# A change to a kernel

A Trainium2 kernel in raw Bass. Each change is traced through the code before it is run; then its result is given, and at the end why.

## The inputs

The reference program's inputs, by name, type and shape:

~~~text
x: float32 [32, 128, 256]
ctx_1024: float32 [32, 128, 256]
g_xattn: float32 [1]
g_ffn: float32 [1]
L0_xattn_Wi: float32 [256, 256]
L0_xattn_bi: float32 [256]
L0_xattn_Wg: float32 [256, 256]
L0_xattn_bg: float32 [256]
L0_xattn_A: float32 [256, 256]
L0_xattn_Bm: float32 [256, 256]
L0_xattn_Wo: float32 [256, 256]
L0_xattn_bo: float32 [256]
L0_xattn_decay: float32 [1, 16, 1]
L0_ffn_W1: float32 [1024, 256]
L0_ffn_b1: float32 [1024]
L0_ffn_W2: float32 [256, 1024]
L0_ffn_b2: float32 [256]
~~~

## The kernel

This version passes the check below. Parts that the changes do not touch are left out, as marked.

~~~python
import concourse.bass as bass
from concourse import mybir
from contextlib import ExitStack
def build(nc, x_in, x_rows_in, ctx_in, wsq_in, w1_in, w2_in, cols_in, rows_in, out):
    f32 = mybir.dt.float32
    f32r = mybir.dt.float32r
    f16 = mybir.dt.float16
    bf16 = mybir.dt.bfloat16
    i32 = mybir.dt.int32
    ALU = mybir.AluOpType
    ACT = mybir.ActivationFunctionType
    AX = mybir.AxisListType
    P = 128
    NC, _, TILES, D = x_in.shape
    K = D // P
    B = ctx_in.shape[3]
    T = ctx_in.shape[4]
    N = B * T
    F = w1_in.shape[2] // P
    PAIRS = F // 2
# ... lines 21 to 23 left out
    HIDDEN_SCALE = 2.0 ** -5
# ... lines 25 to 35 left out
    with ctx:
# ... lines 37 to 41 left out
        wg_hi, wg_lo = sb("wg_hi", [P, K, D], f32r), sb("wg_lo", [P, K, D], f32r)
# ... lines 43 to 47 left out
        wo_hi, wo_lo = sb("wo_hi", [P, K, D], f16), sb("wo_lo", [P, K, D], f16)
        w1_raw, w2_raw = sb("w1_raw", [P, K, F * P]), sb("w2_raw", [P, F, D])
        w1_q, w2_q = sb("w1_q", [P, K, F * P], bf16), sb("w2_q", [P, F, D], bf16)
        side = sb("side", [P, 2 * F * D], bf16)
# ... lines 52 to 54 left out
        bo_g, b2_g = sb("bo_g", [P, D]), sb("b2_g", [P, D])
        b1_s = sb("b1_s", [P, F])
        ident = sb("ident", [P, P])
        ones = sb("ones", [P, P])
        idle = sb("idle", [P, D], bf16)
        minus_half, eps = sb("minus_half", [P, TILES]), sb("eps", [P, TILES])
# ... lines 61 to 71 left out
        gpart = sb("gpart", [P, 2])
# ... lines 73 to 84 left out
        x_res = sb("x_res", [P, 2, TILES, D])
# ... lines 86 to 95 left out
        inp = sb("inp", [P, 2, K, N])
        inp_hi, inp_lo = sb("inp_hi", [P, K, N], f32r), sb("inp_lo", [P, K, N], f32r)
# ... lines 98 to 105 left out
        x1 = sb("x1", [P, 3, TILES, D])
        st2, mv2 = sb("st2", [P, TILES, 6]), sb("mv2", [P, TILES, 2])
        ve2, rs2 = sb("ve2", [P, TILES]), sb("rs2", [P, TILES])
# ... lines 109 to 118 left out
        ret_ps, inp_ps = bank("ret_ps"), bank("inp_ps")
        hid_ps = [bank("hid_ps0"), bank("hid_ps1")]
        y_ps, att_ps = bank("y_ps"), bank("att_ps")
# ... lines 122 to 125 left out
        x_res_in = [sem("x_res_in0"), sem("x_res_in1")]
        cx_in = [sem("cx_in0"), sem("cx_in1")]
        stored = [sem("stored0"), sem("stored1")]
        const_set = sem("const_set")
        idle_set = sem("idle_set")
        dve_prep = sem("dve_prep")
        act_prep = sem("act_prep")
        pool_prep = sem("pool_prep")
        pe_prep = sem("pe_prep")
# ... lines 135 to 138 left out
        ret_set = sem("ret_set")
# ... lines 140 to 144 left out
        inp_sum, inp_set, inp_hi_set, inp_lo_set = sem("inp_sum"), sem("inp_set"), sem("inp_hi_set"), sem("inp_lo_set")
        gate_sum, gate_set = sem("gate_sum"), sem("gate_set")
# ... lines 147 to 151 left out
        bo_added = [sem("bo_added0"), sem("bo_added1")]
        b2_added = [sem("b2_added0"), sem("b2_added1")]
        stats2, mean2, vare2, rstd2, xh2_set = (sem(n) for n in ("stats2", "mean2", "vare2", "rstd2", "xh2_set"))
# ... lines 155 to 166 left out
        def plus(q, d):
            return (q[0], q[1] + d)
        def upto(q, per=1, k=None):
            return number(q) * per + (per if k is None else k)
        def fed(q, j):
            return upto(q, T, j + 1) - 1
        def landed(q):
            return q[0] * 16 + (q[1] // 2 + 1) * 16
        def exists(q):
            return not isinstance(q[0], int) or 0 <= q[1] < NC
        def run(body, first=None):
            for n in range(NC):
                if n == 0 and first:
                    first()
                else:
                    body((0, n))
        def stages(c):
# ... lines 184 to 193 stand in the diff
        def rows_of(t):
            return slice(t * P, (t + 1) * P)
        def quarter(w, n):
            size = F * D // QUARTERS
            return w[:, :, :].rearrange("p k n -> p (k n)")[:, n * size:(n + 1) * size]
        def side_of(n):
            size = F * D // QUARTERS
            return side[:, n * size:(n + 1) * size]
        def step_cols(j):
            return slice(j * B, (j + 1) * B)
# ... lines 204 to 215 stand in the diff
        def _(sp):
            def load_norm(q):
                if exists(plus(q, -2)):
# ... lines 219 to 231 left out
            def store(q):
                sp.wait_ge(*((x1_added[q[1] % 2], landed(q)) if q[1] < NC - 3 else (y_set, upto(q))))
                sp.dma_start(out[number(q)], y[:, q[1] % 2, :, :]).then_inc(stored[q[1] % 2], 16)
            def body(c):
                norm, project, chain, attend, ffn = stages(c)
                if norm:
                    load_norm(norm)
                if chain:
                    if exists(plus(chain, -2)):
                        sp.wait_ge(x1_set, upto(plus(chain, -2)))
# ... lines 242 to 254 left out
        def _(pool):
# ... lines 256 to 267 left out
            def rstd1_of(q):
                pool.wait_ge(mean1, upto(q))
                nc.gpsimd.tensor_tensor(ve1[:, :], mv1[:, :, 1], eps[:, :], ALU.add).then_inc(vare1, 1)
                pool.wait_ge(vare1, upto(q))
                if exists(plus(q, -1)):
                    pool.wait_ge(xh1_set, upto(plus(q, -1)))
                nc.gpsimd.tensor_tensor(rs1[:, :], ve1[:, :], minus_half[:, :], ALU.pow).then_inc(rstd1, 1)
            def shift1_of(q):
                nc.gpsimd.tensor_tensor(off1[:, :], mv1[:, :, 0], minus_one[:, :], ALU.mult).then_inc(negated1, 1)
                pool.wait_ge(negated1, upto(q) - (1 if q is NEXT_CHUNK else 2))
                pool.wait_ge(rstd1, upto(q))
                nc.gpsimd.tensor_tensor(shift1[:, :], off1[:, :], rs1[:, :], ALU.mult).then_inc(shifted1, 1)
# ... lines 280 to 296 left out
            def bound_of(q):
# ... lines 298 to 308 left out
            def scales_of(q):
                par = q[1] % 2
# ... lines 311 to 315 left out
            def add_x1(q):
                pool.wait_ge(y_set, upto(q))
                pool.wait_ge(b2_added[q[1] % 2], landed(q))
                pool.dma_start(y[:, q[1] % 2, :, :], x1[:, q[1] % 3, :, :],
                               accum_op=ALU.add).then_inc(x1_added[q[1] % 2], 16)
# ... lines 321 to 323 left out
            pool.wait_ge(dve_prep, done["inv"])
# ... lines 325 to 331 left out
            shift1_of(NEXT_CHUNK)
            growth()
            bound_of(CHUNK)
            bound_of(NEXT_CHUNK)
# ... lines 336 to 379 stand in the diff
                pool.wait_ge(end_vare, t + 1)
                nc.gpsimd.tensor_tensor(rs2[:, t:t + 1], ve2[:, t:t + 1], minus_half[:, t:t + 1],
                                        ALU.pow).then_inc(end_rstd, 1)
                pool.wait_ge(end_xh, t + 1)
                pool.dma_start(x1[:, LAST[1] % 3, t, :], b2_g[:, :], accum_op=ALU.add).then_inc(end_b2[t], 16)
        @block.scalar
        def _(act):
# ... lines 387 to 389 left out
            act.wait_ge(const_set, 4)
            nc.scalar.activation(unused[:, :], ones[:, 0:1], ACT.Sigmoid)
            act.wait_ge(cols_in_s, 16)
            nc.scalar.activation(gates[:, :], cols[:, C_GX:C_GX + 2], ACT.Tanh).then_inc(act_prep, 1)
            def carry(q):
                act.wait_ge(r_set, upto(q))
                nc.scalar.copy(cx2[:, :, :, 0], r[:, :, :, T]).then_inc(r_carried, 1)
            def square(q):
                act.wait_ge(cx_in[q[1] % 2], landed(q))
                if exists(plus(q, -1)):
                    act.wait_ge(r_set, upto(plus(q, -1)))
                if exists(plus(q, -2)):
                    act.wait_ge(parted, upto(plus(q, -2)))
                nc.scalar.activation(cx2[:, :, :, 1:T + 1], cx[:, q[1] % 2, :, :, :], ACT.Square,
                                     accum_out=sq_sum[:, q[1] % 2:q[1] % 2 + 1]).then_inc(squared, 1)
# ... lines 405 to 425 stand in the diff
                    nc.scalar.copy(bias_bound[:, :], inp_ps[:, 1:2]).then_inc(act_prep, 1)
                    act.wait_ge(act_prep, adone["bias_bound"])
                nc.scalar.activation(inp_bound[:, :], inp_ps[:, 0:1], ACT.Identity,
                                     bias=bias_bound[:, :]).then_inc(bound_set, 1)
            def gate_out(q):
                par = q[1] % 2
                act.wait_ge(gate_sum, upto(q))
                for m in range(K):
                    last = nc.scalar.activation(gate[:, par, m, :], ret_ps[:, m * N:(m + 1) * N], ACT.Sigmoid,
                                                bias=cols[:, C_BG + m:C_BG + m + 1],
                                                scale=inv_unit[:, par:par + 1] if exists(plus(q, -1)) else 1.0)
                last.then_inc(gate_set, 1)
            def rest_high(q):
                act.wait_ge(rest_set, 1)
                nc.scalar.copy(rest_hi[:, :, :], rest[:, :, :]).then_inc(rest_hi_set, 1)
            def norm_apply(q):
                act.wait_ge(shifted1, upto(q) - (1 if q is NEXT_CHUNK else 2))
                act.wait_ge(xh1_t, upto(plus(q, -1)))
                act.wait_ge(x_norm_in[q[1] % 2], landed(q))
                for t in range(TILES):
                    last = nc.scalar.activation(xh1[:, t, :], x_norm[:, q[1] % 2, t, :], ACT.Identity,
                                                bias=shift1[:, t:t + 1], scale=rs1[:, t:t + 1])
                last.then_inc(xh1_set, 1)
            def state_high(q):
                act.wait_ge(state_set, upto(q, T))
                nc.scalar.mul(s_hi[:, :, :], state[:, q[1] % 2, :, :], OUT_SCALE).then_inc(s_hi_set, 1)
            def normed_high(q):
                act.wait_ge(xh2_t, upto(q))
                nc.scalar.mul(xt_hi[:, q[1] % 2, :, :], att_ps[:, :].rearrange("p (k n) -> p k n", k=K), S_X).then_inc(xt_hi_set, 1)
            def hidden(q, p):
# ... lines 456 to 460 left out
                for u in range(2):
                    last = nc.scalar.activation(hid[:, p % 2, u, :], hid_ps[p % 2][:, u * N:(u + 1) * N], ACT.Relu,
                                                bias=b1_s[:, 2 * p + u:2 * p + u + 1], scale=HIDDEN_SCALE)
                last.then_inc(hid_set, 1)
            def hidden_high(q, p):
                act.wait_ge(hid_set, upto(q, PAIRS, p + 1))
                nc.scalar.copy(h_hi[:, 2 * p:2 * p + 2, :], hid[:, p % 2, :, :]).then_inc(h_hi_set, 1)
            def y_out(q):
                if exists(plus(q, -2)):
                    act.wait_ge(stored[q[1] % 2], landed(plus(q, -2)))
                act.wait_ge(y_sum, upto(q))
                nc.scalar.mul(y[:, q[1] % 2, :, :], y_ps[:, :].rearrange("p (t d) -> p t d", t=TILES),
                              gate_sc[:, 1:2]).then_inc(y_set, 1)
            def tanh_step(q, j):
                act.wait_ge(step_sum, upto(q, T, j + 1))
                nc.scalar.activation(state[:, q[1] % 2, :, step_cols(j)],
                                     pre_ps[q[1] % 2][:, :].rearrange("p (k n) -> p k n", k=K)[:, :, step_cols(j)],
                                     ACT.Tanh, scale=tanh_unit[:, q[1] % 2:q[1] % 2 + 1] if exists(plus(q, -1)) else I_CH
                                     ).then_inc(state_set, 1)
# ... lines 480 to 486 left out
            def scaled_high(high, weight, by):
                act.wait_ge(wsq_in_s[weight], 16)
                nc.scalar.mul(high[:, :, :], wsq[weight][:, :, :], by).then_inc(act_prep, 1)
            def side_sign(n):
                w, piece = n // QUARTERS, n % QUARTERS
                act.wait_ge(dve_prep, done["thr"])
# ... lines 493 to 499 stand in the diff
            gate_out((0, 0))
            act.wait_ge(pool_prep, pdone["s_a"])
# ... lines 502 to 505 left out
            act.wait_ge(act_prep, adone["gates"])
            act.wait_ge(rows_in_s, 16)
            nc.scalar.mul(b2_g[:, :], rows[:, 1, :], gates[:, 1:2])
            nc.scalar.mul(bo_g[:, :], rows[:, 0, :], gates[:, 0:1]).then_inc(act_prep, 1)
            def end_state_high(t):
                act.wait_ge(state_set, upto(LAST, T, (t + 1) * (T // TILES)))
                nc.scalar.mul(s_hi[:, :, rows_of(t)], state[:, PAR, :, rows_of(t)], OUT_SCALE).then_inc(end_s_hi, 1)
# ... lines 513 to 516 left out
            def end_hidden(t, h):
                act.wait_ge(end_hid_sum, 2 * t + h + 1)
                if t == 0:
                    act.wait_ge(h_lo_set, upto(NEXT, PAIRS, PAIRS - 1 + h))
# ... lines 521 to 523 left out
                for u in range(4):
                    last = nc.scalar.activation(whole[:, u * P:(u + 1) * P], hid_ps[h][:, u * P:(u + 1) * P], ACT.Relu,
                                                bias=b1_s[:, 4 * h + u:4 * h + u + 1], scale=HIDDEN_SCALE)
# ... lines 527 to 530 left out
            def first():
# ... lines 532 to 534 left out
                tanh_step(CHUNK, 1)
                half_sum(1)
                tanh_step(CHUNK, 2)
                bound_out(NEXT_CHUNK)
# ... lines 539 to 545 stand in the diff
                half_sum(3).then_inc(act_prep, 1)
                tanh_step(CHUNK, 5)
                gate_out(NEXT_CHUNK)
                tanh_step(CHUNK, 6)
                tanh_step(CHUNK, 7)
                carry(NEXT_CHUNK)
# ... lines 552 to 588 stand in the diff
                hidden(NEXT, p)
                hidden_high(NEXT, p)
# ... lines 591 to 600 left out
        def _(dve):
            def prep(name, ins):
                ins.then_inc(dve_prep, 1)
                dve.wait_ge(dve_prep, done[name])
            def norm_stats(q):
                dve.wait_ge(x_norm_in[q[1] % 2], landed(q))
                for t in range(TILES):
                    last = nc.vector.bn_stats(st1[:, t, :], x_norm[:, q[1] % 2, t, :])
                last.then_inc(stats1, 1)
                dve.wait_ge(stats1, upto(q))
            def norm_mean(q):
                for t in range(TILES):
                    last = nc.vector.bn_aggr(mv1[:, t, :], st1[:, t, :])
                last.then_inc(mean1, 1)
            def norm_apply(q):
# ... lines 616 to 622 left out
            def scan(q):
# ... lines 624 to 630 left out
            def retain(q):
                dve.wait_ge(xh1_t, upto(q))
                dve.wait_ge(r_set, upto(q))
                nc.vector.tensor_tensor(ret[:, :, :].rearrange("p k (b t) -> p k b t", t=T),
                                        ret_ps[:, :].rearrange("p (k b t) -> p k b t", k=K, t=T),
                                        r[:, :, :, 1:T + 1], ALU.mult).then_inc(ret_set, 1)
            def inp_low(q):
                dve.wait_ge(inp_hi_set, upto(q))
                nc.vector.tensor_tensor(inp_lo[:, :, :], inp[:, q[1] % 2, :, :], inp_hi[:, :, :].bitcast(f32),
                                        ALU.subtract).then_inc(inp_lo_set, 1)
# ... lines 641 to 649 left out
            def gated_state(q, j):
                par = q[1] % 2
                if j == 0:
                    before = state[:, 1 - par, :, step_cols(T - 1)]
                    if exists(plus(q, -1)):
                        dve.wait_ge(state_set, upto(plus(q, -1), T))
                    else:
                        dve.wait_ge(const_set, 4)
                else:
                    before = state[:, par, :, step_cols(j - 1)]
                    dve.wait_ge(state_set, upto(q, T, j))
# ... lines 661 to 667 stand in the diff
                    if j == 0:
                        dve.wait_ge(gate_set, upto(q))
                    dve.wait_ge(mix_set, upto(plus(q, -1), T, j + 1))
# ... lines 671 to 681 left out
            def unit_of(q):
                par = q[1] % 2
# ... lines 684 to 687 left out
                nc.vector.reciprocal(unit[:, par:par + 1], inv_unit[:, par:par + 1]).then_inc(unit_set, 1)
            def state_low(q):
                dve.wait_ge(s_hi_set, upto(q))
                nc.vector.scalar_tensor_tensor(out=s_lo[:, :, :], in0=state[:, q[1] % 2, :, :], scalar=OUT_SCALE,
                                               in1=s_hi[:, :, :], op0=ALU.mult, op1=ALU.subtract).then_inc(s_lo_set, 1)
            def residual(q):
                par = q[1] % 2
# ... lines 695 to 701 left out
            def x1_stats(q):
                dve.wait_ge(x1_set, upto(q))
                for t in range(TILES):
                    last = nc.vector.bn_stats(st2[:, t, :], x1[:, q[1] % 3, t, :])
                last.then_inc(stats2, 1)
                dve.wait_ge(stats2, upto(q))
            def x1_mean(q):
                for t in range(TILES):
                    last = nc.vector.bn_aggr(mv2[:, t, :], st2[:, t, :])
                last.then_inc(mean2, 1)
            def x1_apply(q):
                dve.wait_ge(rstd2, upto(q))
                for t in range(TILES):
                    last = nc.vector.tensor_scalar(xh2[:, t, :], x1[:, q[1] % 3, t, :], mv2[:, t, 0:1], rs2[:, t:t + 1],
                                                   ALU.subtract, ALU.mult)
                last.then_inc(xh2_set, 1)
            def normed_low(q):
                dve.wait_ge(xt_hi_set, upto(q))
                nc.vector.scalar_tensor_tensor(out=xt_lo[:, q[1] % 2, :, :], in0=att_ps[:, :].rearrange("p (k n) -> p k n", k=K),
                                               scalar=S_X, in1=xt_hi[:, q[1] % 2, :, :],
                                               op0=ALU.mult, op1=ALU.subtract).then_inc(xt_lo_set, 1)
            def hidden_low(q, p):
                dve.wait_ge(h_hi_set, upto(q, PAIRS, p + 1))
                nc.vector.tensor_tensor(h_lo[:, 2 * p:2 * p + 2, :], hid[:, p % 2, :, :],
                                        h_hi[:, 2 * p:2 * p + 2, :], ALU.subtract).then_inc(h_lo_set, 1)
            def finish(q):
# ... lines 728 to 734 left out
            def end_state_low(t):
                dve.wait_ge(end_s_hi, t + 1)
                nc.vector.scalar_tensor_tensor(out=s_lo[:, :, rows_of(t)], in0=state[:, PAR, :, rows_of(t)],
                                               scalar=OUT_SCALE, in1=s_hi[:, :, rows_of(t)],
                                               op0=ALU.mult, op1=ALU.subtract).then_inc(end_s_lo, 1)
            def end_residual(t):
# ... lines 741 to 831 left out
                prep("gates_out", nc.vector.tensor_scalar(b1_s[:, :], cols[:, C_B1:C_B1 + F], S_H, None, ALU.mult))
            def sums_of_partition():
                dve.wait_ge(act_prep, adone["sums"])
                prep("gpart", nc.vector.tensor_reduce(gpart[:, :], gsum[:, :].rearrange("p (w h) -> p w h", w=2),
                                                                  AX.X, ALU.add))
# ... lines 837 to 841 left out
            def ternary(n):
                w, piece = n // QUARTERS, n % QUARTERS
                raw = quarter((w1_raw, w2_raw)[w], piece)
                dve.wait_ge(act_prep, adone[f"side{n}"])
                nc.vector.scalar_tensor_tensor(out=quarter((w1_q, w2_q)[w], piece), in0=raw, scalar=thr[:, w:w + 1],
                                               in1=side_of(n), op0=ALU.is_gt, op1=ALU.min).then_inc(dve_prep, 1)
            def first():
# ... lines 849 to 858 left out
                dve.wait_ge(act_prep, adone["c"])
# ... lines 860 to 866 left out
                scaled_low("wo", wo_hi, wo_lo, WO, S_WO)
                threshold()
                gated_state(CHUNK, 7)
                dve.wait_ge(pool_prep, pdone["sc"])
# ... lines 871 to 933 stand in the diff
            hidden_low(NEXT, 0)
            end_residual(1)
            hidden_low(NEXT, 1)
# ... lines 937 to 949 left out
        def _(pe):
# ... lines 951 to 960 left out
            def normed_t(q):
# ... lines 962 to 967 left out
            def high_terms(ps, w_hi, w_lo, v_hi, start=True):
# ... lines 969 to 975 left out
            def low_terms(ps, w_hi, v_lo, stop=True):
                for m in range(K):
                    cut = slice(m * P, (m + 1) * P)
                    for k in range(K):
                        last = nc.tensor.matmul(ps[:, m * N:(m + 1) * N], w_hi[:, k, cut], v_lo[:, k, :],
                                                start=False, stop=stop and k == K - 1, skip_group_check=True)
# ... lines 982 to 988 stand in the diff
            def inp_product(q, m):
                if m == 0:
                    pe.wait_ge(ret_set, upto(q))
                    if exists(plus(q, -1)):
                        pe.wait_ge(bound_set, number(q))
# ... lines 994 to 1004 stand in the diff
                if m == 0 and exists(plus(q, -2)):
                    pe.wait_ge(state_set, upto(plus(q, -2), T))
                high, low = (c_hi, c_lo) if exists(plus(q, -1)) else (bm_hi, bm_lo)
                parts(lambda m: pre_ps[q[1] % 2][:, m * N:(m + 1) * N], high, low, inp_hi, inp_lo,
                      start=True, stop=False, blocks=(m,))
# ... lines 1010 to 1014 left out
            def step(q, j):
# ... lines 1016 to 1023 left out
                for m in range(K):
                    for k in range(K):
                        last = nc.tensor.matmul(pre_ps[q[1] % 2][:, m * N + j * B:m * N + (j + 1) * B],
                                                a_hi[:, k, m * P:(m + 1) * P], m_lo[:, k, :],
                                                start=False, stop=k == K - 1, skip_group_check=True)
                last.then_inc(step_sum, 1)
# ... lines 1030 to 1035 stand in the diff
                    last = nc.tensor.matmul(att_ps[:, t * D:(t + 1) * D], s[:, k, cut], w[:, k, :],
                                            start=n == 0, stop=n == len(terms) - 1)
                if t == TILES - 1:
                    last.then_inc(att_sum, 1)
            def x1_t(q):
                pe.wait_ge(xh2_set, upto(q))
                for t in range(TILES):
                    for k in range(K):
                        last = nc.tensor.transpose(att_ps[:, k * N + t * P:k * N + (t + 1) * P],
                                                   xh2[:, t, k * P:(k + 1) * P], ident[:, :])
                last.then_inc(xh2_t, 1)
# ... lines 1047 to 1052 stand in the diff
                    pe.wait_ge(hid_set, upto(plus(q, -1), PAIRS, PAIRS + p - 1))
                par = q[1] % 2
# ... lines 1055 to 1060 left out
                last.then_inc(hid_sum, 1)
            def y_product(q, f):
# ... lines 1063 to 1068 stand in the diff
                                                start=f == 0 and t == 0 and h is h_hi,
                                                stop=f == F - 1 and h is h_lo, skip_group_check=True)
                if f == F - 1:
                    last.then_inc(y_sum, 1)
            def end_output(t):
# ... lines 1074 to 1086 left out
            def end_hidden_product(t, h):
                pe.wait_ge(end_xt_lo, t + 1)
                if t == 0:
                    pe.wait_ge(hid_set, upto(NEXT, PAIRS, PAIRS - 1 + h))
# ... lines 1091 to 1109 left out
            def keep_warm(n):
                for _ in range(n):
                    nc.tensor.matmul(hid_ps[1][:, 0:D], idle[:, 0:P], idle[:, :], start=True, stop=True)
# ... lines 1113 to 1116 left out
            pe.wait_ge(const_set, 5)
# ... lines 1118 to 1122 left out
            pe.wait_ge(dve_prep, done["mx"])
            nc.tensor.transpose(att_ps[0:3, 0:P], mx[:, :], ident[:, :]).then_inc(pe_prep, 1)
            keep_warm(WARM["mx"])
            pe.wait_ge(dve_prep, done["mx_d"])
# ... lines 1127 to 1133 stand in the diff
            from_inp((0, 0), 1)
            keep_warm(WARM["rest"])
            pe.wait_ge(dve_prep, done["aw_lo"])
            from_rest((0, 0)).then_inc(step_sum, 1)
            def first():
                pe.wait_ge(dve_prep, done["a_lo"])
# ... lines 1140 to 1144 left out
                bound_product(NEXT_CHUNK)
                step(CHUNK, 3)
                inp_product(NEXT_CHUNK, 0)
# ... lines 1148 to 1158 stand in the diff
                pe.wait_ge(dve_prep, done["c_lo"])
                from_inp(NEXT_CHUNK, 0)
                from_inp(NEXT_CHUNK, 1)
                step(CHUNK, 7)
# ... lines 1163 to 1207 stand in the diff
            end_output(1)
            hidden_product(NEXT, 2)
# ... lines 1210 to 1226 left out
def kernel(x, ctx_1024, g_xattn, g_ffn, L0_xattn_Wi, L0_xattn_bi, L0_xattn_Wg, L0_xattn_bg, L0_xattn_A,
# ... lines 1228 to 1231 left out
    P, T = 128, 8
    x, ctx = np.asarray(x), np.asarray(ctx_1024)
    B, S, D = x.shape
    NC, K, TILES = S // T, D // P, T * B // P
# ... lines 1236 to 1257 left out
    args.append(nc.dram_tensor("y_out", (NC, P, TILES, D), mybir.dt.float32, kind="ExternalOutput").ap())
# ... lines 1259 to 1261 left out
~~~

## The check

Each version is built for the chip and then run in the instruction-level simulator with its race detector on. The run must end, and the outputs must be finite and agree with the reference within bounds. A version can fail by a data race, a semaphore race, a deadlock, NaN or inf, wrong values, a read of memory that it has not written, or a refusal by the build. The simulator fills memory that was never written with NaN and refuses most reads of bytes that still belong to an earlier tile.

## Change 1, to the kernel above

~~~diff
--- before.py
+++ after.py
@@ -184,10 +184,8 @@
             if not isinstance(c[0], int):
                 return plus(c, 2), plus(c, 1), c, plus(c, -1), plus(c, -2)
             return tuple(plus(c, d) if exists(plus(c, d)) else None for d in (2, 1, 0, -1, -2))
-        SIGN_AT = {(1, 0): 0, (1, 1): 2, (1, 2): 1, (1, 4): 3, (1, 6): 4, (1, 7): 5, (2, 1): 6, (2, 3): 7}
-        TERNARY_AT = {(1, 1): 0, (1, 3): 2, (1, 5): 1, (1, 7): 3, (2, 0): 4, (2, 1): 5, (2, 3): 6, (2, 5): 7}
+        TERNARY_ORDER = (0, 2, 1, 3, 4, 5, 6, 7)
         CHUNK, NEXT_CHUNK, THIRD = (0, 0), (0, 1), (0, 2)
-        HIDDEN_SLOTS = (0, 1, 2, 5)
         LAST, NEXT = (0, NC - 1), (0, NC - 2)
         PAR = (NC - 1) % 2
         END_ATT, END_T, END_Y = (ret_ps, att_ps), (inp_ps, pre_ps[1 - PAR]), (inp_ps, ret_ps)
@@ -204,12 +202,12 @@
         QUARTERS = 4
         PREP = ["zero", "keep", "mx", "mx_t", "mx_d", "bound", "top", "inv", "s_ch", "bm_lo", "aw_lo",
                 "a_lo", "tops_raw", "tops", "c_lo", "gpart", "wo_lo", "gmean", "thr", "gates_out"]
-        PREP += [f"ternary{n}" for n in TERNARY_AT.values()]
+        PREP += [f"ternary{n}" for n in TERNARY_ORDER]
         done = {name: n + 1 for n, name in enumerate(PREP)}
         APREP = ["gates", "wg", "bm", "aw", "a", "bo_b2", "bias_bound", "wo", "c", "sums"]
         PPREP = ["wg_lo", "s_a", "sc"]
         pdone = {name: n + 1 for n, name in enumerate(PPREP)}
-        APREP += [f"side{n}" for n in SIGN_AT.values()]
+        APREP += [f"side{n}" for n in TERNARY_ORDER]
         adone = {name: n + 1 for n, name in enumerate(APREP)}
         block = ctx.enter_context(nc.Block())
         @block.sync
@@ -336,44 +334,47 @@
             pool.wait_ge(wsq_in_s[WA], 16)
             pool.wait_ge(bm_again, 16)
             pool.dma_start(c_sum[:, :, :], wsq[WA][:, :, :], accum_op=ALU.add).then_inc(c_added, 16)
+            def rstd2_of(q):
+                pool.wait_ge(mean2, upto(q))
+                nc.gpsimd.tensor_tensor(ve2[:, :], mv2[:, :, 1], eps[:, :], ALU.add).then_inc(vare2, 1)
+                pool.wait_ge(vare2, upto(q))
+                nc.gpsimd.tensor_tensor(rs2[:, :], ve2[:, :], minus_half[:, :], ALU.pow).then_inc(rstd2, 1)
+            def add_b2(q):
+                pool.wait_ge(const_set, 5)
+                pool.wait_ge(xh2_set, upto(q))
+                pool.dma_start(x1[:, q[1] % 3, :, :], b2_g[:, :].unsqueeze(1).to_broadcast([P, TILES, D]),
+                               accum_op=ALU.add).then_inc(b2_added[q[1] % 2], 16)
+            def add_bo(q):
+                if q == CHUNK:
+                    pool.wait_ge(act_prep, adone["bo_b2"])
+                pool.wait_ge(x_res_in[q[1] % 2], landed(q))
+                pool.dma_start(x_res[:, q[1] % 2, :, :], bo_g[:, :].unsqueeze(1).to_broadcast([P, TILES, D]),
+                               accum_op=ALU.add).then_inc(bo_added[q[1] % 2], 16)
+            def first():
+                scales_of(NEXT_CHUNK)
+                rstd1_of(THIRD)
+                add_bo(CHUNK)
+                bound_of(THIRD)
             def body(c):
                 norm, project, chain, attend, ffn = stages(c)
-                peeled = c[1] if isinstance(c[0], int) else None
+                peeled = c[1]
+                if peeled == NC - 1:
+                    add_bo(LAST)
                 if project:
                     scales_of(project)
                 if norm:
                     rstd1_of(norm)
-                    if peeled != 0:
-                        shift1_of(norm)
-                    if not attend:
-                        bound_of(norm)
+                    shift1_of(norm)
                 if exists(plus(c, -3)):
                     add_x1(plus(c, -3))
-                if peeled == NC - 1:
-                    pool.wait_ge(x_res_in[PAR], landed(LAST))
-                    pool.dma_start(x_res[:, PAR, :, :], bo_g[:, :].unsqueeze(1).to_broadcast([P, TILES, D]),
-                                   accum_op=ALU.add).then_inc(bo_added[PAR], 16)
                 if attend:
-                    if chain and peeled != NC - 1:
-                        pool.wait_ge(x_res_in[chain[1] % 2], landed(chain))
-                    pool.wait_ge(mean2, upto(attend))
-                    nc.gpsimd.tensor_tensor(ve2[:, :], mv2[:, :, 1], eps[:, :], ALU.add).then_inc(vare2, 1)
-                    pool.wait_ge(vare2, upto(attend))
-                    nc.gpsimd.tensor_tensor(rs2[:, :], ve2[:, :], minus_half[:, :], ALU.pow).then_inc(rstd2, 1)
-                    pool.wait_ge(const_set, 5)
-                    pool.wait_ge(xh2_set, upto(attend))
-                    pool.dma_start(x1[:, attend[1] % 3, :, :], b2_g[:, :].unsqueeze(1).to_broadcast([P, TILES, D]),
-                                   accum_op=ALU.add).then_inc(b2_added[attend[1] % 2], 16)
-                    if norm:
-                        bound_of(norm)
+                    rstd2_of(attend)
+                    add_b2(attend)
+                if norm:
+                    bound_of(norm)
                 if chain and peeled != NC - 1:
-                    if isinstance(c[0], int) and c[1] == 0:
-                        pool.wait_ge(act_prep, adone["bo_b2"])
-                    if not attend:
-                        pool.wait_ge(x_res_in[chain[1] % 2], landed(chain))
-                    pool.dma_start(x_res[:, chain[1] % 2, :, :], bo_g[:, :].unsqueeze(1).to_broadcast([P, TILES, D]),
-                                   accum_op=ALU.add).then_inc(bo_added[chain[1] % 2], 16)
-            run(body)
+                    add_bo(chain)
+            run(body, first)
             for t in range(TILES):
                 pool.wait_ge(end_mean, t + 1)
                 nc.gpsimd.tensor_tensor(ve2[:, t:t + 1], mv2[:, t, 1:2], eps[:, t:t + 1], ALU.add).then_inc(end_vare, 1)
@@ -405,21 +406,20 @@
             square((0, 0))
             act.wait_ge(wsq_in_s[WG], 16)
             nc.scalar.copy(wg_hi[:, :, :], wsq[WG][:, :, :]).then_inc(act_prep, 1)
-            def inp_out(q):
+            def inp_out(q, m):
                 par = q[1] % 2
                 if exists(plus(q, -1)):
                     act.wait_ge(scales_set, number(q))
                     scale, bias = unit[:, par:par + 1], bi_unit[:, par, :]
                 else:
                     scale, bias = 1.0, cols[:, C_BI:C_BI + K]
-                act.wait_ge(inp_sum, upto(q))
-                for m in range(K):
-                    last = nc.scalar.activation(inp[:, par, m, :].rearrange("p (t b) -> p b t", t=T),
-                                                inp_ps[:, m * N:(m + 1) * N].rearrange("p (b t) -> p b t", t=T), ACT.Identity,
-                                                bias=bias[:, m:m + 1], scale=scale)
-                last.then_inc(inp_set, 1)
-                act.wait_ge(inp_set, upto(q))
-                nc.scalar.copy(inp_hi[:, :, :], inp[:, par, :, :]).then_inc(inp_hi_set, 1)
+                act.wait_ge(inp_sum, upto(q, K))
+                nc.scalar.activation(inp[:, par, m, :].rearrange("p (t b) -> p b t", t=T),
+                                     inp_ps[:, m * N:(m + 1) * N].rearrange("p (b t) -> p b t", t=T), ACT.Identity,
+                                     bias=bias[:, m:m + 1], scale=scale).then_inc(inp_set, 1)
+            def inp_high(q):
+                act.wait_ge(inp_set, upto(q, K))
+                nc.scalar.copy(inp_hi[:, :, :], inp[:, q[1] % 2, :, :]).then_inc(inp_hi_set, 1)
             def bound_out(q):
                 act.wait_ge(bound_sum, number(q))
                 if q is NEXT_CHUNK:
@@ -493,7 +493,9 @@
                 nc.scalar.activation(side_of(n), quarter((w1_raw, w2_raw)[w], piece), ACT.Sign,
                                      bias=thr[:, w:w + 1]).then_inc(act_prep, 1)
             half_sum(0)
-            inp_out((0, 0))
+            inp_out((0, 0), 0)
+            inp_out((0, 0), 1)
+            inp_high((0, 0))
             act.wait_ge(dve_prep, done["s_ch"])
             scaled_high(bm_hi, BM, S_CH)
             scaled_high(aw_hi, WA, S_CH)
@@ -539,7 +541,9 @@
                 scaled_high(wo_hi, WO, S_WO)
                 tanh_step(CHUNK, 3)
                 half_sum(2)
-                inp_out(NEXT_CHUNK)
+                inp_out(NEXT_CHUNK, 0)
+                inp_out(NEXT_CHUNK, 1)
+                inp_high(NEXT_CHUNK)
                 tanh_step(CHUNK, 4)
                 act.wait_ge(c_added, 16)
                 nc.scalar.mul(c_hi[:, :, :], c_sum[:, :, :], S_A).then_inc(act_prep, 1)
@@ -552,37 +556,72 @@
                 square(THIRD)
             def body(c):
                 norm, project, chain, attend, ffn = stages(c)
-                peeled = c[1] if isinstance(c[0], int) else None
+                peeled = c[1]
                 if attend:
                     state_high(attend)
-                for j in range(T):
-                    if chain:
-                        tanh_step(chain, j)
-                    if j == 0 and project:
-                        bound_out(project)
-                    if j in HIDDEN_SLOTS and ffn:
-                        hidden(ffn, HIDDEN_SLOTS.index(j))
-                        hidden_high(ffn, HIDDEN_SLOTS.index(j))
-                    if j == 3 and exists(plus(c, -3)):
-                        if peeled == 3:
-                            act.wait_ge(dve_prep, done["gates_out"])
-                        y_out(plus(c, -3))
-                    if j == T // TILES and peeled == NC - 1:
-                        end_state_high(0)
-                    if j == 3 and norm:
-                        carry(project)
-                        square(norm)
-                    if j == 4 and project:
-                        inp_out(project)
-                    if j == 6:
-                        if project:
-                            gate_out(project)
-                        if norm:
-                            norm_apply(norm)
-                    if j == 7 and attend:
-                        normed_high(attend)
-                    if (peeled, j) in SIGN_AT:
-                        side_sign(SIGN_AT[peeled, j])
+                if chain:
+                    tanh_step(chain, 0)
+                if project:
+                    bound_out(project)
+                if ffn:
+                    hidden(ffn, 0)
+                    hidden_high(ffn, 0)
+                if peeled == 1:
+                    side_sign(0)
+                if chain:
+                    tanh_step(chain, 1)
+                if ffn:
+                    hidden(ffn, 1)
+                    hidden_high(ffn, 1)
+                if peeled == 1:
+                    side_sign(2)
+                if peeled == 2:
+                    side_sign(6)
+                if chain:
+                    tanh_step(chain, 2)
+                if ffn:
+                    hidden(ffn, 2)
+                    hidden_high(ffn, 2)
+                if peeled == 1:
+                    side_sign(1)
+                if chain:
+                    tanh_step(chain, 3)
+                if exists(plus(c, -3)):
+                    y_out(plus(c, -3))
+                if norm:
+                    carry(project)
+                    square(norm)
+                if peeled == 2:
+                    side_sign(7)
+                if chain:
+                    tanh_step(chain, 4)
+                if peeled == NC - 1:
+                    end_state_high(0)
+                if project:
+                    inp_out(project, 0)
+                    inp_out(project, 1)
+                    inp_high(project)
+                if peeled == 1:
+                    side_sign(3)
+                if chain:
+                    tanh_step(chain, 5)
+                if ffn:
+                    hidden(ffn, 3)
+                    hidden_high(ffn, 3)
+                if chain:
+                    tanh_step(chain, 6)
+                if project:
+                    gate_out(project)
+                if norm:
+                    norm_apply(norm)
+                if peeled == 1:
+                    side_sign(4)
+                if chain:
+                    tanh_step(chain, 7)
+                if attend:
+                    normed_high(attend)
+                if peeled == 1:
+                    side_sign(5)
             run(body, first)
             end_state_high(1)
             for p in (0, 1):
@@ -661,7 +700,7 @@
                 now = gate[:, par, :, step_cols(j)]
                 if exists(plus(q, -1)):
                     if j == 0:
-                        dve.wait_ge(inp_set, upto(q))
+                        dve.wait_ge(inp_set, upto(q, K))
                     nc.vector.scalar_tensor_tensor(out=mix[:, :, :], in0=before, scalar=unit[:, par:par + 1],
                                                    in1=inp[:, par, :, step_cols(j)], op0=ALU.mult,
                                                    op1=ALU.subtract).then_inc(mix_set, 1)
@@ -871,63 +910,78 @@
                 gates_of_columns()
             def body(c):
                 norm, project, chain, attend, ffn = stages(c)
-                peeled = c[1] if isinstance(c[0], int) else None
-                for j in range(T):
-                    if chain:
-                        gated_state(chain, j)
-                    if j == 0:
-                        if peeled == 1:
-                            scan(project)
-                        if attend:
-                            state_low(attend)
-                        if norm and peeled != 1:
-                            norm_stats(norm)
-                            norm_mean(norm)
-                        if project:
-                            unit_of(project)
-                    if j == 1:
-                        if project:
-                            retain(project)
-                        if ffn:
-                            hidden_low(ffn, 0)
-                    if j == 2:
-                        if attend:
-                            residual(attend)
-                        if ffn:
-                            hidden_low(ffn, 1)
-                        if peeled == 1:
-                            norm_stats(norm)
-                            norm_mean(norm)
-                    if j == 3:
-                        if attend:
-                            x1_stats(attend)
-                        if ffn:
-                            hidden_low(ffn, 2)
-                        if attend:
-                            x1_mean(attend)
-                    if j == 4:
-                        if attend:
-                            x1_apply(attend)
-                    if j == 5:
-                        if project:
-                            inp_low(project)
-                        if ffn:
-                            hidden_low(ffn, 3)
-                    if j == 6:
-                        if norm:
-                            scan(norm)
-                    if j == 7:
-                        if attend:
-                            normed_low(attend)
-                        if ffn and peeled == NC - 1:
-                            finish(ffn)
-                    if peeled == NC - 1:
-                        if j == 5:
-                            end_state_low(0)
-                        if j == 7:
-                            end_residual(0)
-                    if (peeled, j) in TERNARY_AT:
-                        ternary(TERNARY_AT[peeled, j])
+                peeled = c[1]
+                if chain:
+                    gated_state(chain, 0)
+                if peeled == 1:
+                    scan(project)
+                if attend:
+                    state_low(attend)
+                if norm:
+                    norm_stats(norm)
+                    norm_mean(norm)
+                if project:
+                    unit_of(project)
+                if peeled == 2:
+                    ternary(4)
+                if chain:
+                    gated_state(chain, 1)
+                if project:
+                    retain(project)
+                if ffn:
+                    hidden_low(ffn, 0)
+                if peeled == 1:
+                    ternary(0)
+                if peeled == 2:
+                    ternary(5)
+                if chain:
+                    gated_state(chain, 2)
+                if attend:
+                    residual(attend)
+                if ffn:
+                    hidden_low(ffn, 1)
+                if chain:
+                    gated_state(chain, 3)
+                if attend:
+                    x1_stats(attend)
+                if ffn:
+                    hidden_low(ffn, 2)
+                if attend:
+                    x1_mean(attend)
+                if peeled == 1:
+                    ternary(2)
+                if peeled == 2:
+                    ternary(6)
+                if chain:
+                    gated_state(chain, 4)
+                if attend:
+                    x1_apply(attend)
+                if chain:
+                    gated_state(chain, 5)
+                if project:
+                    inp_low(project)
+                if ffn:
+                    hidden_low(ffn, 3)
+                if peeled == 1:
+                    ternary(1)
+                if peeled == 2:
+                    ternary(7)
+                if peeled == NC - 1:
+                    end_state_low(0)
+                if chain:
+                    gated_state(chain, 6)
+                if norm:
+                    scan(norm)
+                if chain:
+                    gated_state(chain, 7)
+                if attend:
+                    normed_low(attend)
+                if peeled == 1:
+                    ternary(3)
+                if ffn and peeled == NC - 1:
+                    finish(ffn)
+                if peeled == NC - 1:
+                    end_residual(0)
             run(body, first)
             end_state_low(1)
             end_apply(0)
@@ -982,7 +1036,7 @@
                 return last
             def bound_product(q):
                 pe.wait_ge(bounded, upto(q))
-                pe.wait_ge(inp_set, upto(plus(q, -1)))
+                pe.wait_ge(inp_set, upto(plus(q, -1), K))
                 width = 2 if q is NEXT_CHUNK else 1
                 nc.tensor.matmul(inp_ps[:, 0:width], ones[:, :], bounds[:, 1:1 + width], start=True,
                                  stop=True).then_inc(bound_sum, 1)
@@ -994,11 +1048,11 @@
                 for k in range(K):
                     last = nc.tensor.matmul(inp_ps[:, m * N:(m + 1) * N], wsq[WI][:, k, m * P:(m + 1) * P], ret[:, k, :],
                                             start=k == 0, stop=k == K - 1)
-                if m == K - 1:
-                    last.then_inc(inp_sum, 1)
-            def gate_product(q):
+                last.then_inc(inp_sum, 1)
+            def gate_high(q):
                 pe.wait_ge(inp_hi_set, upto(q))
                 high_terms(ret_ps, wg_hi, wg_lo, inp_hi)
+            def gate_low(q):
                 pe.wait_ge(inp_lo_set, upto(q))
                 low_terms(ret_ps, wg_hi, inp_lo).then_inc(gate_sum, 1)
             def from_inp(q, m):
@@ -1030,6 +1084,8 @@
             def output_product(q, t):
                 if t == 0:
                     pe.wait_ge(s_lo_set, upto(q))
+                if q == CHUNK and t == 0:
+                    pe.wait_ge(dve_prep, done["wo_lo"])
                 cut = slice(t * P, (t + 1) * P)
                 terms = [(s, w, k) for k in range(K) for s, w in ((s_hi, wo_hi), (s_hi, wo_lo), (s_lo, wo_hi))]
                 for n, (s, w, k) in enumerate(terms):
@@ -1047,6 +1103,8 @@
             def hidden_product(q, p):
                 if p == 0:
                     pe.wait_ge(xt_lo_set, upto(q))
+                if q == CHUNK and p % 2 == 0:
+                    pe.wait_ge(dve_prep, done[f"ternary{2 + p // 2}"])
                 if p >= 2:
                     pe.wait_ge(hid_set, upto(q, PAIRS, p - 1))
                 elif exists(plus(q, -1)):
@@ -1063,6 +1121,8 @@
                 if f == 0 and exists(plus(q, -1)):
                     pe.wait_ge(y_set, upto(plus(q, -1)))
                 pe.wait_ge(h_lo_set, upto(q, PAIRS, f // 2 + 1))
+                if q == CHUNK and f >= 2 and f % 2 == 0:
+                    pe.wait_ge(dve_prep, done[f"ternary{QUARTERS + f // 2}"])
                 for t in range(TILES):
                     for h in (h_hi, h_lo):
                         last = nc.tensor.matmul(y_ps[:, t * D:(t + 1) * D], h[:, f, t * P:(t + 1) * P], w2_q[:, f, :],
@@ -1127,7 +1187,8 @@
             nc.tensor.matmul(y_ps[:, 0:3], ones[0:3, :], mx_d[:, :], start=True, stop=True).then_inc(pe_prep, 1)
             keep_warm(WARM["top"])
             pe.wait_ge(pool_prep, pdone["wg_lo"])
-            gate_product((0, 0))
+            gate_high((0, 0))
+            gate_low((0, 0))
             keep_warm(WARM["bm"])
             pe.wait_ge(dve_prep, done["bm_lo"])
             from_inp((0, 0), 0)
@@ -1148,11 +1209,9 @@
                 inp_product(NEXT_CHUNK, 1)
                 step(CHUNK, 4)
                 keep_warm(10)
-                pe.wait_ge(inp_hi_set, upto(NEXT_CHUNK))
-                high_terms(ret_ps, wg_hi, wg_lo, inp_hi)
+                gate_high(NEXT_CHUNK)
                 step(CHUNK, 5)
-                pe.wait_ge(inp_lo_set, upto(NEXT_CHUNK))
-                low_terms(ret_ps, wg_hi, inp_lo).then_inc(gate_sum, 1)
+                gate_low(NEXT_CHUNK)
                 pe.wait_ge(dve_prep, done["gpart"])
                 nc.tensor.matmul(y_ps[:, 0:2], ones[:, :], gpart[:, :], start=True, stop=True).then_inc(pe_prep, 1)
                 step(CHUNK, 6)
@@ -1163,45 +1222,73 @@
                 bound_product(THIRD)
             def body(c):
                 norm, project, chain, attend, ffn = stages(c)
-                peeled = c[1] if isinstance(c[0], int) else None
-                for j in range(T):
-                    if chain:
-                        step(chain, j)
-                    if j == 3 and project:
-                        inp_product(project, 1)
-                    if ffn and j < PAIRS:
-                        if peeled == 2 and j in (0, 2):
-                            pe.wait_ge(dve_prep, done[f"ternary{(2, 3)[j // 2]}"])
-                        hidden_product(ffn, j)
-                    if j == 0 and project:
-                        normed_t(project)
-                    if j < TILES and attend:
-                        if peeled == 1 and j == 0:
-                            pe.wait_ge(dve_prep, done["wo_lo"])
-                        output_product(attend, j)
-                    if j == 2 and project:
-                        inp_product(project, 0)
-                    if j == 5 and attend:
-                        x1_t(attend)
-                    if j == 5 and project:
-                        gate_product(project)
-                    if ffn:
-                        for f in {4: (0, 1, 2, 3), 6: (4, 5), 7: (6, 7)}.get(j, ()):
-                            if peeled == 2 and f in (2, 4, 6):
-                                pe.wait_ge(dve_prep, done[f"ternary{QUARTERS + f // 2}"])
-                            y_product(ffn, f)
-                    if j == 6 and peeled == NC - 1:
-                        end_output(0)
-                    if project and j >= 6:
-                        from_inp(project, j - 6)
-                    if j == 7 and norm:
-                        bound_product(norm)
-                    if peeled == 0 and j == 2:
-                        pe.wait_ge(dve_prep, done["gpart"])
-                        nc.tensor.matmul(y_ps[:, 0:2], ones[:, :], gpart[:, :], start=True,
-                                         stop=True).then_inc(pe_prep, 1)
-                    if peeled == 1 and j in (2, 3, 5, 6, 7):
-                        keep_warm(4)
+                peeled = c[1]
+                if chain:
+                    step(chain, 0)
+                if ffn:
+                    hidden_product(ffn, 0)
+                if project:
+                    normed_t(project)
+                if attend:
+                    output_product(attend, 0)
+                if chain:
+                    step(chain, 1)
+                if ffn:
+                    hidden_product(ffn, 1)
+                if attend:
+                    output_product(attend, 1)
+                if chain:
+                    step(chain, 2)
+                if ffn:
+                    hidden_product(ffn, 2)
+                if project:
+                    inp_product(project, 0)
+                if peeled == 1:
+                    keep_warm(4)
+                if chain:
+                    step(chain, 3)
+                if project:
+                    inp_product(project, 1)
+                if ffn:
+                    hidden_product(ffn, 3)
+                if peeled == 1:
+                    keep_warm(4)
+                if chain:
+                    step(chain, 4)
+                if ffn:
+                    y_product(ffn, 0)
+                    y_product(ffn, 1)
+                    y_product(ffn, 2)
+                    y_product(ffn, 3)
+                if chain:
+                    step(chain, 5)
+                if attend:
+                    x1_t(attend)
+                if project:
+                    gate_high(project)
+                    gate_low(project)
+                if peeled == 1:
+                    keep_warm(4)
+                if chain:
+                    step(chain, 6)
+                if ffn:
+                    y_product(ffn, 4)
+                    y_product(ffn, 5)
+                if project:
+                    from_inp(project, 0)
+                if peeled == NC - 1:
+                    end_output(0)
+                if peeled == 1:
+                    keep_warm(4)
+                if chain:
+                    step(chain, 7)
+                if ffn:
+                    y_product(ffn, 6)
+                    y_product(ffn, 7)
+                if project:
+                    from_inp(project, 1)
+                if norm:
+                    bound_product(norm)
             run(body, first)
             hidden_product(NEXT, 0)
             hidden_product(NEXT, 1)
~~~

### Trace

1. The diff in order.
- Tables: `SIGN_AT`, `TERNARY_AT`, `HIDDEN_SLOTS` go; `TERNARY_ORDER` feeds `PREP` and `APREP`.
- Pool: `rstd2_of`, `add_b2`, `add_bo` and a `first`; `add_bo(LAST)` moves to the top of the last trip; the early `x_res_in` wait goes.
- ACT: `inp_out` splits per `m`, with `inp_high`; `inp_set` now counts K per chunk. The body is unrolled and the `gates_out` wait is dropped.
- DVE: `inp_set` wait scaled by K; body unrolled; `norm_stats`/`norm_mean` of trip 1 move to slot 0 (`st1`, `mv1`).
- PE: `bound_product` wait scaled; `inp_sum` once per `m`; gate split; `wo_lo` and ternary waits move into helpers; body unrolled, one `keep_warm(4)` and the trip-0 `gpart` block gone.

2. Tables. The old `TERNARY_AT` values read 0,2,1,3,4,5,6,7, and the `SIGN_AT` values read the same. `done` and `adone` are therefore unchanged. New DVE issue order: trip 1 has `ternary(0)`, `(2)`, `(1)`, `(3)`; trip 2 has 4,5,6,7. New ACT order: trip 1 has sides 0,2,1,3,4,5; trip 2 has 6,7. Both match the counter order, so a wait on `done[...]` still names its own instruction.

3. Is `inp_sum` consistent? `inp_product` now ends each `m` with `last.then_inc(inp_sum, 1)`. The diff treats m=0 and m=1, and K=2 fits the two calls. Chunk 0 brings it to 2, chunk 1 to 4, chunk 5 to 12. ACT waits `inp_sum, upto(q, K)`: 2, 4, 12. Both ACT reads of bank `inp_ps` start after both products, so no write of m=1 meets a read of m=0 in the bank. The Trainium skill says two engines on one bank and quadrant collide even at disjoint columns; waiting for the full K avoids that.

4. `inp_set`: two increments per chunk from ACT. `inp_high` waits `upto(q, K)`; `gated_state` waits `upto(q, K)`; `bound_product` waits `upto(plus(q, -1), K)`. For q=(0,2) the last is 4, both reads of chunk 1, before the bound matmul overwrites `inp_ps`. Then `inp_product` waits `bound_set`, which follows ACT's read of the bound. `inp_low` goes through `inp_hi_set`, still one per chunk. No printed consumer retains the old count; the remaining code of chunk 0's `gated_state` is left out, as are the end helpers.

5. Callers. `inp_out((0, 0), 0/1)`, `inp_out(NEXT_CHUNK, 0/1)` and `inp_out(project, 0/1)` each have their `inp_high`. `gate_product` becomes `gate_high` plus `gate_low` in the prologue, `first` and body. In `first` they replace the identical inline lines around `step(CHUNK, 5)`. `gate_sum` still rises once per chunk.

6. Does dropping `act.wait_ge(dve_prep, done["gates_out"])` uncover `gate_sc` in `y_out`, or `b1_s`? First `y_out` is chunk 0 in trip 3. It waits `y_sum` of chunk 0. On PE, `y_product(CHUNK, 2)` waits `done["ternary5"]`, which in `PREP` stands after `gates_out`, and DVE reaches it only after `prep("gates_out", ...)` has waited for its own completion. So DVE → `dve_prep` → PE → `y_sum` → ACT orders the read. `hidden(CHUNK, 0)` is covered likewise by `ternary2` in `hidden_product`.

7. ACT body by slot. Old j=0: tanh, bound, hidden 0, sign 0; new the same. Slots 1, 2 and 5 carry hidden 1, 2, 3. Slot 3: `y_out`, carry, square, sign 7. Slot 4: old `j == T // TILES` is 4 with T=8 and TILES=2, and `end_state_high(0)` follows `tanh_step(chain, 4)`, whose fourth-state requirement `state_set, upto(LAST, T, 4)` was met by slots 0 to 3. Slots 6 and 7 match. No order changed.

8. DVE body. The one real move is `norm_stats((0,3))` in trip 1 from after `residual` to slot 0. Can it hang? It waits `x_norm_in[1]` for chunk 3. SP begins trip 1 with `load_norm`, whose slot-reuse wait concerns chunk 1, consumed before the chunk loop needs chunk 1's products; its exact lines are left out. Nothing printed makes that load depend on `residual(CHUNK)`, so no cycle appears.

9. Can it overwrite `mv1` while Pool still reads chunk 2's? Pool's `rstd1_of(THIRD)` reads `mv1` to make `ve1`. Pool never calls `shift1_of(THIRD)`, in either version, and the "- 2" in `negated1`/`shifted1` waits fits this: q=3 gives 4-2=2, the second shift. So chunk 2's apply must be DVE's `norm_apply`, which needs `rs1`. It cannot be in the DVE body, so it lies in the left-out part of `first`, before trip 1. With it waiting for `rstd1`, Pool's read is over before `norm_mean((0,3))`. The wait itself is left out.

10. For later trips, `norm_mean(q)` follows `gated_state(chain, 0)`, which waits `state_set` of the previous chunk in full. ACT issued that `tanh_step(…, 7)` after its `norm_apply`, which waited `shifted1`. Pool's reads of `mv1` are thereby closed. The skill describes the ACT queue as strict FIFO; the deciding fact is the wait met earlier in ACT's stream.

11. Pool `first`: scales of chunk 1, rstd of chunk 2, `add_bo(CHUNK)`, then `bound_of(THIRD)`; formerly the last two were swapped. `add_bo` waits `bo_b2`, which ACT posts before its own `first`, and the first `x_res` load, which has no `x1_set` wait. So `bounded` for chunk 2 is delayed, not blocked. `bo_g` and `b2_g` are both ready by that act_prep count, so `add_b2` later is covered as well.

12. Last trip: `add_bo(LAST)` now precedes `add_x1` of chunk NC-4. Could SP's load of LAST wait on that add? SP's printed chain part waits only `x1_set` of LAST-2, produced in trip NC-2 by DVE `residual`. A store waiting `x1_added` for NC-4 would block only if it preceded the load; `load_norm` is absent and the chain part is the next printed. The store call and load lines are left out; printed lines show no cycle. The slot's old reader finished before `x1_set`, so the accumulate has no live overlap.

13. Middle Pool trip, c=4: scales(5), rstd/shift(6), `add_x1(1)`, rstd2/b2(3), bound(6), `add_bo(4)`. The removed early `x_res_in` wait reappears inside `add_bo`, directly before the DMA. Order is otherwise unchanged.

14. PE. `wo_lo` is waited at `output_product(CHUNK, 0)`, before any matmul reads `wo_lo`. p=0 waits ternary2 (0 and 2 precede it), p=2 waits ternary3. f=2,4,6 wait ternary5,6,7; f=0 is covered by `h_lo_set`, since `ternary(4)` precedes `hidden_low(ffn, 0)` on DVE with inc order through FIFO queue and the later waits unchanged. DVE issues ternary7 in slot 5, needed by PE in slot 7: no cycle. The lost `keep_warm` fed only `hid_ps[1]` with throwaway values, overwritten by `start=True` groups.

15. Forecast. No fault emerges. The riskiest new access is `norm_mean((0,3))` on `mv1` in trip 1, closed by chunk 2's apply having to precede it on DVE; second is the earlier `add_bo(LAST)`, closed by `pool.wait_ge(x_res_in[q[1] % 2], landed(q))` on a load that waits only for `x1_set`. The version should pass, with some doubt left by the unprinted lines.

Verdict before the run: it passes the check (chance of passing: 88 in 100).

### Result

The version passed the check.

## Why change 1 passed

A near version failed with a data race:

~~~text
PsumBankConflict: PSUM bank conflict (core 0): Activation READ(inp_ps) and the earlier PE WRITE(inp_ps) both use PSUM bank 3, partitions 0-31, and nothing orders them: the earlier instruction is PE instruction #51 and engine Activation is only synchronized with PE instructions through #49.
Prior Instruction I-3641 :  PE Matmult out=[dt.float32@inp_ps_set+256:[[512, 128], [1, 256]]] in=[dt.float32@ret_set+256:[[512, 128], [1, 256]], dt.float32@wsq0_set+384:[[512, 128], [1, 128]]] start_tensor_calc=False stop_tensor_calc=True tile_size=(128, 128) tile_position=(0, 0)  update:S[inp_sum]++1
[cut]
~~~

From that version to this one (the hunks that bear on the fault; 16 others are left out):

~~~diff
--- before.py
+++ after.py
@@ -411,5 +414,5 @@
                 else:
                     scale, bias = 1.0, cols[:, C_BI:C_BI + K]
-                act.wait_ge(inp_sum, upto(q, K, m + 1))
+                act.wait_ge(inp_sum, upto(q, K))
                 nc.scalar.activation(inp[:, par, m, :].rearrange("p (t b) -> p b t", t=T),
                                      inp_ps[:, m * N:(m + 1) * N].rearrange("p (b t) -> p b t", t=T), ACT.Identity,
~~~

It holds because ACT's `inp_out` reads `inp_ps` only after both PE products of that chunk are complete. Both halves of the bank are written by `inp_product(q, 0)` and `inp_product(q, 1)`, and each now increments `inp_sum`. `inp_out(q, m)` waits `act.wait_ge(inp_sum, upto(q, K))` for either `m`: `number(q) * K + K`, so 2 for the first chunk and 4 for the second.

The near version waited `upto(q, K, m + 1)`, so m=0 needed only 1 in the first chunk. The message shows that gap. The earlier write is a PE matmul at `inp_ps_set+256` with stop True, and 384 in `wsq0_set` is 256 + 128, so k=1, m=1. ACT was synchronized only through #49, likely the last matmul of m=0, while #51 wrote the other columns of bank 3. The m=0 read of the first chunk is likely the reading side.

The deciding rule is in the message and the Trainium skill's PSUM page: two engines must not use one bank and quadrant at once, even at disjoint columns. On a chip the skill gives a `PSUM_COLLISION` error with mostly wrong read data; not run there.

The trace in hindsight. The forecast was right. Step 3 decided it: it named the full-K wait and the disjoint-column collision that the near version then showed, although step 15 ranked `mv1` and `add_bo(LAST)` as riskier. Steps 4, 8, 9, 11 and 12 rested partly on left-out lines: the end helpers, the `load_norm` wait, chunk 2's apply in DVE's `first`, and the SP load and store order. The pass settles, in the simulator only, the doubts about `norm_mean((0,3))` on `mv1` and about a cycle through the earlier `add_bo(LAST)`.

To carry over. When one completion increment is split into one per block and the blocks share a PSUM bank, check that the reader on another engine still waits for the last block's write to that bank, not merely for the columns it reads, unless the later blocks' writes are ordered after the read.
